# Moving the group-norm weight and bonus step of the final routing stage from the Vector engine to GpSimd for all batches after the first

A Trainium2 kernel in raw Bass, reviewed for correctness before it was run.

## The reference

~~~python
import numpy as np
import jax
import jax.numpy as jnp
def _softmax(x, axis=-1):
    return jax.nn.softmax(x, axis=axis)
def _gelu(x):
    return jax.nn.gelu(x, approximate=True)
def _silu(x):
    return jax.nn.silu(x)
def _sigmoid(x):
    return jax.nn.sigmoid(x)
def _layernorm(x, axis=-1, eps=1e-05):
    m = jnp.mean(x, axis=axis, keepdims=True)
    v = jnp.var(x, axis=axis, keepdims=True)
    return (x - m) / jnp.sqrt(v + eps)
def _scatter_add(tgt, idx, src, axis=0):
    return tgt.at[idx].add(src)
def _segment_sum(src, seg, n):
    return jax.ops.segment_sum(src, seg, n)
kernel_name = 'mk_hybrid_d1_jaxref_r4_6315c4'
def setup_inputs(seed: int=0):
    np.random.seed(seed)
    _w = jnp.asarray
    def _L0_attn_a_setup():
        import jax, jax.numpy as jnp
        import numpy as np
        import math
        B, S, H, NH = (2, 512, 256, 16)
        DK = H // NH
        key = jax.random.key(seed)
        k1, k2, k3 = jax.random.split(key, 3)
        scale = 1.0 / math.sqrt(H)
        return {'x': jax.random.normal(k1, (B, S, H), dtype=jnp.float32), 'w_attn': jax.random.normal(k2, (H, 3 * H), dtype=jnp.float32) * scale, 'b_attn': jnp.zeros((3 * H,), dtype=jnp.float32), 'w_proj': jax.random.normal(k3, (H, H), dtype=jnp.float32) * scale, 'b_proj': jnp.zeros((H,), dtype=jnp.float32)}
    _L0_attn_a_in = _L0_attn_a_setup()
    def _L0_attn_b_setup():
        import jax, jax.numpy as jnp
        import numpy as np
        B, T, C, H = (2, 512, 256, 16)
        D = C // H
        RW, RA, RG = (64, 64, 128)
        EPS = 1e-05
        def _rwkv7_scan(r, log_w, k, v, a, b):
            Bn, Tn, Hn, Dn = r.shape
            def step(S, xs):
                r_t, w_t, k_t, v_t, a_t, b_t = xs
                sa = jnp.einsum('bhij,bhj->bhi', S, a_t)
                S = S * jnp.exp(w_t)[:, :, None, :] + sa[..., None] * b_t[:, :, None, :] + v_t[..., None] * k_t[:, :, None, :]
                o_t = jnp.einsum('bhij,bhj->bhi', S, r_t)
                return (S, o_t)
            S0 = jnp.zeros((Bn, Hn, Dn, Dn), r.dtype)
            xs = tuple((jnp.swapaxes(x, 0, 1) for x in (r, log_w, k, v, a, b)))
            _, o = jax.lax.scan(step, S0, xs)
            return jnp.swapaxes(o, 0, 1)
        key = jax.random.key(seed)
        ks = iter(jax.random.split(key, 40))
        n = lambda s, sc=0.02: jax.random.normal(next(ks), s, jnp.float32) * sc
        u = lambda s: jax.random.uniform(next(ks), s, jnp.float32)
        return dict(hidden_states=jax.random.normal(next(ks), (B, T, C), jnp.float32), x_r=u((C,)), x_w=u((C,)), x_k=u((C,)), x_v=u((C,)), x_a=u((C,)), x_g=u((C,)), k_k=u((C,)), k_a=u((C,)), r_k=n((H, D), 0.1), W_r=n((C, C)), W_k=n((C, C)), W_v=n((C, C)), W_o=n((C, C)), w_lora_a=n((C, RW)), w_lora_b=n((RW, C)), w_lora_bias=n((C,), 0.1), a_lora_a=n((C, RA)), a_lora_b=n((RA, C)), a_lora_bias=jnp.zeros((C,), jnp.float32), g_lora_a=n((C, RG)), g_lora_b=n((RG, C)), g_lora_bias=jnp.zeros((C,), jnp.float32), gn_weight=jnp.ones((C,), jnp.float32), gn_bias=jnp.zeros((C,), jnp.float32))
    _L0_attn_b_in = _L0_attn_b_setup()
    def _L0_ffn_setup():
        import jax, jax.numpy as jnp
        import numpy as np
        B, L, H, E, I = (4, 512, 256, 8, 1024)
        S = B * L
        CAP_FACTOR_EVAL = 2.0
        MIN_CAP = 4
        _cap = int(np.floor(CAP_FACTOR_EVAL * S / E))
        _cap += _cap % 2
        CAPACITY = max(_cap, MIN_CAP)
        def _layer_norm(x, g, b, eps=1e-05):
            mu = x.mean(-1, keepdims=True)
            var = ((x - mu) ** 2).mean(-1, keepdims=True)
            return (x - mu) * jax.lax.rsqrt(var + eps) * g + b
        key = jax.random.key(seed)
        ks = jax.random.split(key, 8)
        gate_std = float(np.sqrt(0.1 / H))
        return {'inputs': jax.random.normal(ks[0], (B, L, H), jnp.float32), 'gate_weight': jax.random.normal(ks[1], (E, H), jnp.float32) * gate_std, 'ln_gamma': jnp.ones((H,), jnp.float32), 'ln_beta': jnp.zeros((H,), jnp.float32), 'wi': jax.random.normal(ks[2], (E, H, I), jnp.float32) * float(1.0 / np.sqrt(H)), 'wo': jax.random.normal(ks[3], (E, I, H), jnp.float32) * float(1.0 / np.sqrt(I)), 'conf_w1': jax.random.normal(ks[4], (H // 2, H), jnp.float32) * float(np.sqrt(2.0 / (H + H // 2))), 'conf_b1': -jnp.ones((H // 2,), jnp.float32), 'conf_w2': jax.random.normal(ks[5], (1, H // 2), jnp.float32) * float(np.sqrt(2.0 / (1 + H // 2))), 'conf_b2': -jnp.ones((1,), jnp.float32), 'comp_w': jax.random.normal(ks[6], (1, H), jnp.float32) * float(1.0 / np.sqrt(H)), 'comp_b': jnp.zeros((1,), jnp.float32)}
    _L0_ffn_in = _L0_ffn_setup()
    _d = {'L0_attn_a_x': _L0_attn_a_in['x'], 'L0_attn_a_w_attn': _L0_attn_a_in['w_attn'], 'L0_attn_a_b_attn': _L0_attn_a_in['b_attn'], 'L0_attn_a_w_proj': _L0_attn_a_in['w_proj'], 'L0_attn_a_b_proj': _L0_attn_a_in['b_proj'], 'L0_attn_b_x_r': _L0_attn_b_in['x_r'], 'L0_attn_b_x_w': _L0_attn_b_in['x_w'], 'L0_attn_b_x_k': _L0_attn_b_in['x_k'], 'L0_attn_b_x_v': _L0_attn_b_in['x_v'], 'L0_attn_b_x_a': _L0_attn_b_in['x_a'], 'L0_attn_b_x_g': _L0_attn_b_in['x_g'], 'L0_attn_b_k_k': _L0_attn_b_in['k_k'], 'L0_attn_b_k_a': _L0_attn_b_in['k_a'], 'L0_attn_b_r_k': _L0_attn_b_in['r_k'], 'L0_attn_b_W_r': _L0_attn_b_in['W_r'], 'L0_attn_b_W_k': _L0_attn_b_in['W_k'], 'L0_attn_b_W_v': _L0_attn_b_in['W_v'], 'L0_attn_b_W_o': _L0_attn_b_in['W_o'], 'L0_attn_b_w_lora_a': _L0_attn_b_in['w_lora_a'], 'L0_attn_b_w_lora_b': _L0_attn_b_in['w_lora_b'], 'L0_attn_b_w_lora_bias': _L0_attn_b_in['w_lora_bias'], 'L0_attn_b_a_lora_a': _L0_attn_b_in['a_lora_a'], 'L0_attn_b_a_lora_b': _L0_attn_b_in['a_lora_b'], 'L0_attn_b_a_lora_bias': _L0_attn_b_in['a_lora_bias'], 'L0_attn_b_g_lora_a': _L0_attn_b_in['g_lora_a'], 'L0_attn_b_g_lora_b': _L0_attn_b_in['g_lora_b'], 'L0_attn_b_g_lora_bias': _L0_attn_b_in['g_lora_bias'], 'L0_attn_b_gn_weight': _L0_attn_b_in['gn_weight'], 'L0_attn_b_gn_bias': _L0_attn_b_in['gn_bias'], 'L0_ffn_gate_weight': _L0_ffn_in['gate_weight'], 'L0_ffn_ln_gamma': _L0_ffn_in['ln_gamma'], 'L0_ffn_ln_beta': _L0_ffn_in['ln_beta'], 'L0_ffn_wi': _L0_ffn_in['wi'], 'L0_ffn_wo': _L0_ffn_in['wo'], 'L0_ffn_conf_w1': _L0_ffn_in['conf_w1'], 'L0_ffn_conf_b1': _L0_ffn_in['conf_b1'], 'L0_ffn_conf_w2': _L0_ffn_in['conf_w2'], 'L0_ffn_conf_b2': _L0_ffn_in['conf_b2'], 'L0_ffn_comp_w': _L0_ffn_in['comp_w'], 'L0_ffn_comp_b': _L0_ffn_in['comp_b']}
    _x0 = _d['L0_attn_a_x']
    _d['L0_attn_a_x'] = jax.random.normal(jax.random.fold_in(jax.random.key(seed), 1), (8, 1024, 256), dtype=_x0.dtype)
    del _x0
    return _d
def reference(L0_attn_a_x, L0_attn_a_w_attn, L0_attn_a_b_attn, L0_attn_a_w_proj, L0_attn_a_b_proj, L0_attn_b_x_r, L0_attn_b_x_w, L0_attn_b_x_k, L0_attn_b_x_v, L0_attn_b_x_a, L0_attn_b_x_g, L0_attn_b_k_k, L0_attn_b_k_a, L0_attn_b_r_k, L0_attn_b_W_r, L0_attn_b_W_k, L0_attn_b_W_v, L0_attn_b_W_o, L0_attn_b_w_lora_a, L0_attn_b_w_lora_b, L0_attn_b_w_lora_bias, L0_attn_b_a_lora_a, L0_attn_b_a_lora_b, L0_attn_b_a_lora_bias, L0_attn_b_g_lora_a, L0_attn_b_g_lora_b, L0_attn_b_g_lora_bias, L0_attn_b_gn_weight, L0_attn_b_gn_bias, L0_ffn_gate_weight, L0_ffn_ln_gamma, L0_ffn_ln_beta, L0_ffn_wi, L0_ffn_wo, L0_ffn_conf_w1, L0_ffn_conf_b1, L0_ffn_conf_w2, L0_ffn_conf_b2, L0_ffn_comp_w, L0_ffn_comp_b):
    def _L0_attn_a_ref(x, w_attn, b_attn, w_proj, b_proj):
        import jax, jax.numpy as jnp
        import numpy as np
        import math
        B, S, H, NH = (2, 512, 256, 16)
        DK = H // NH
        bs, seq_len, hidden = x.shape
        qkv = x @ w_attn + b_attn
        q, k, v = jnp.split(qkv, 3, axis=-1)
        def heads(t):
            return t.reshape(bs, seq_len, NH, DK).transpose(0, 2, 1, 3)
        q, k, v = (heads(q), heads(k), heads(v))
        scores = jnp.einsum('bhqd,bhkd->bhqk', q, k) / math.sqrt(DK)
        causal = jnp.tril(jnp.ones((seq_len, seq_len), dtype=bool))
        scores = jnp.where(causal[None, None], scores, -jnp.inf)
        attn = jax.nn.softmax(scores, axis=-1)
        out = jnp.einsum('bhqk,bhkd->bhqd', attn, v)
        out = out.transpose(0, 2, 1, 3).reshape(bs, seq_len, hidden)
        return out @ w_proj + b_proj
    def _L0_attn_b_ref(hidden_states, x_r, x_w, x_k, x_v, x_a, x_g, k_k, k_a, r_k, W_r, W_k, W_v, W_o, w_lora_a, w_lora_b, w_lora_bias, a_lora_a, a_lora_b, a_lora_bias, g_lora_a, g_lora_b, g_lora_bias, gn_weight, gn_bias):
        import jax, jax.numpy as jnp
        import numpy as np
        B, T, C, H = (2, 512, 256, 16)
        D = C // H
        RW, RA, RG = (64, 64, 128)
        EPS = 1e-05
        def _rwkv7_scan(r, log_w, k, v, a, b):
            Bn, Tn, Hn, Dn = r.shape
            def step(S, xs):
                r_t, w_t, k_t, v_t, a_t, b_t = xs
                sa = jnp.einsum('bhij,bhj->bhi', S, a_t)
                S = S * jnp.exp(w_t)[:, :, None, :] + sa[..., None] * b_t[:, :, None, :] + v_t[..., None] * k_t[:, :, None, :]
                o_t = jnp.einsum('bhij,bhj->bhi', S, r_t)
                return (S, o_t)
            S0 = jnp.zeros((Bn, Hn, Dn, Dn), r.dtype)
            xs = tuple((jnp.swapaxes(x, 0, 1) for x in (r, log_w, k, v, a, b)))
            _, o = jax.lax.scan(step, S0, xs)
            return jnp.swapaxes(o, 0, 1)
        Bn, Tn, Cn = hidden_states.shape
        shifted = jnp.concatenate([jnp.zeros_like(hidden_states[:, :1]), hidden_states[:, :-1]], axis=1)
        delta = shifted - hidden_states
        xr = hidden_states + delta * x_r
        xw = hidden_states + delta * x_w
        xk = hidden_states + delta * x_k
        xv = hidden_states + delta * x_v
        xa = hidden_states + delta * x_a
        r = xr @ W_r
        log_w = -jax.nn.softplus(-(jnp.tanh(xw @ w_lora_a) @ w_lora_b + w_lora_bias)) - 0.5
        k = xk @ W_k
        v = xv @ W_v
        a = jax.nn.sigmoid(xa @ a_lora_a @ a_lora_b + a_lora_bias)
        g = jax.nn.sigmoid(r @ g_lora_a) @ g_lora_b + g_lora_bias
        kk = (k * k_k).reshape(Bn, Tn, H, D)
        kk = kk / jnp.maximum(jnp.linalg.norm(kk, axis=-1, keepdims=True), 1e-12)
        k = k * (1.0 + (a - 1.0) * k_a)
        rh = r.reshape(Bn, Tn, H, D)
        wh = log_w.reshape(Bn, Tn, H, D)
        kh = k.reshape(Bn, Tn, H, D)
        vh = v.reshape(Bn, Tn, H, D)
        ah = a.reshape(Bn, Tn, H, D)
        o = _rwkv7_scan(rh, wh, kh, vh, -kk, kk * ah)
        mu = o.mean(-1, keepdims=True)
        var = ((o - mu) ** 2).mean(-1, keepdims=True)
        o_flat = ((o - mu) * jax.lax.rsqrt(var + EPS)).reshape(Bn, Tn, C) * gn_weight + gn_bias
        bonus = ((rh * kh * r_k).sum(-1, keepdims=True) * vh).reshape(Bn, Tn, C)
        o_flat = o_flat + bonus
        return o_flat * g @ W_o
    def _L0_ffn_ref(inputs, gate_weight, ln_gamma, ln_beta, wi, wo, conf_w1, conf_b1, conf_w2, conf_b2, comp_w, comp_b):
        import jax, jax.numpy as jnp
        import numpy as np
        B, L, H, E, I = (4, 512, 256, 8, 1024)
        S = B * L
        CAP_FACTOR_EVAL = 2.0
        MIN_CAP = 4
        _cap = int(np.floor(CAP_FACTOR_EVAL * S / E))
        _cap += _cap % 2
        CAPACITY = max(_cap, MIN_CAP)
        def _layer_norm(x, g, b, eps=1e-05):
            mu = x.mean(-1, keepdims=True)
            var = ((x - mu) ** 2).mean(-1, keepdims=True)
            return (x - mu) * jax.lax.rsqrt(var + eps) * g + b
        tokens = inputs.reshape(-1, H)
        residual = tokens
        tokens = _layer_norm(tokens, ln_gamma, ln_beta)
        complexity_score = jax.nn.sigmoid(tokens @ comp_w.T + comp_b).mean()
        hdn = jax.nn.relu(tokens @ conf_w1.T + conf_b1)
        confidence_score = jax.nn.sigmoid(hdn @ conf_w2.T + conf_b2).mean()
        logits = tokens.astype(jnp.float32) @ gate_weight.astype(jnp.float32).T
        probs = jax.nn.softmax(logits, axis=-1)
        top1 = jnp.argmax(logits, axis=-1)
        onehot = jax.nn.one_hot(top1, E, dtype=jnp.int32)
        rank_e = jnp.cumsum(onehot, axis=0) - onehot
        rank = jnp.sum(rank_e * onehot, axis=-1)
        keep = rank < CAPACITY
        weight = jnp.take_along_axis(probs, top1[:, None], axis=-1)[:, 0]
        weight = (weight * keep).astype(tokens.dtype)
        slot = jnp.where(keep, rank, 0)
        dispatch = jnp.zeros((E, CAPACITY, H), tokens.dtype)
        dispatch = dispatch.at[top1, slot].add(tokens * keep[:, None])
        h = jax.nn.gelu(jnp.einsum('ech,ehi->eci', dispatch, wi), approximate=False)
        expert_out = jnp.einsum('eci,eih->ech', h, wo)
        combined = weight[:, None] * expert_out[top1, slot]
        out = (residual + combined).reshape(inputs.shape)
        return out
    x = L0_attn_a_x
    x = x + _L0_attn_a_ref(_layernorm(x, axis=-1), L0_attn_a_w_attn, L0_attn_a_b_attn, L0_attn_a_w_proj, L0_attn_a_b_proj)
    x = x + _L0_ffn_ref(_layernorm(x, axis=-1), L0_ffn_gate_weight, L0_ffn_ln_gamma, L0_ffn_ln_beta, L0_ffn_wi, L0_ffn_wo, L0_ffn_conf_w1, L0_ffn_conf_b1, L0_ffn_conf_w2, L0_ffn_conf_b2, L0_ffn_comp_w, L0_ffn_comp_b)
    x = x + _L0_attn_b_ref(_layernorm(x, axis=-1), L0_attn_b_x_r, L0_attn_b_x_w, L0_attn_b_x_k, L0_attn_b_x_v, L0_attn_b_x_a, L0_attn_b_x_g, L0_attn_b_k_k, L0_attn_b_k_a, L0_attn_b_r_k, L0_attn_b_W_r, L0_attn_b_W_k, L0_attn_b_W_v, L0_attn_b_W_o, L0_attn_b_w_lora_a, L0_attn_b_w_lora_b, L0_attn_b_w_lora_bias, L0_attn_b_a_lora_a, L0_attn_b_a_lora_b, L0_attn_b_a_lora_bias, L0_attn_b_g_lora_a, L0_attn_b_g_lora_b, L0_attn_b_g_lora_bias, L0_attn_b_gn_weight, L0_attn_b_gn_bias)
    x = x + _L0_ffn_ref(_layernorm(x, axis=-1), L0_ffn_gate_weight, L0_ffn_ln_gamma, L0_ffn_ln_beta, L0_ffn_wi, L0_ffn_wo, L0_ffn_conf_w1, L0_ffn_conf_b1, L0_ffn_conf_w2, L0_ffn_conf_b2, L0_ffn_comp_w, L0_ffn_comp_b)
    return x
_drawn_inputs = setup_inputs
def setup_inputs(seed=0):
    import zlib
    import numpy as np
    out = dict(_drawn_inputs(seed))
    spreads = {'L0_attn_a_b_attn': (0.0, 0.1),
     'L0_attn_a_b_proj': (0.0, 0.1),
     'L0_attn_b_a_lora_bias': (0.0, 0.8),
     'L0_attn_b_g_lora_bias': (0.0, 0.48),
     'L0_attn_b_gn_weight': (1.0, 0.6),
     'L0_attn_b_gn_bias': (0.0, 0.8),
     'L0_ffn_ln_gamma': (1.0, 0.2),
     'L0_ffn_ln_beta': (0.0, 0.1),
     'L0_ffn_conf_b1': (-1.0, 0.2)}
    factors = {'L0_attn_b_x_r': 3.625,
     'L0_attn_b_x_w': 8.0,
     'L0_attn_b_x_k': 3.83,
     'L0_attn_b_x_v': 4.246,
     'L0_attn_b_x_a': 8.0,
     'L0_attn_b_k_k': 8.0,
     'L0_attn_b_k_a': 7.696,
     'L0_attn_b_r_k': 8.0,
     'L0_attn_b_w_lora_a': 8.0,
     'L0_attn_b_w_lora_b': 8.0,
     'L0_attn_b_w_lora_bias': 8.0,
     'L0_attn_b_a_lora_a': 8.0,
     'L0_attn_b_a_lora_b': 8.0,
     'L0_attn_b_g_lora_a': 8.0,
     'L0_attn_b_g_lora_b': 2.883}
    for name, (base, spread) in spreads.items():
        noise = np.random.default_rng([zlib.crc32(name.encode()), seed]).standard_normal(out[name].shape)
        drawn = base * np.exp(spread * noise) if base else spread * noise
        out[name] = jnp.asarray(drawn.astype(out[name].dtype))
    for name, factor in factors.items():
        out[name] = (out[name] * factor).astype(out[name].dtype)
    return out
~~~

## The kernel before

This version passed the check below.

Parts that the change does not touch are left out, as marked.

~~~python
from collections import namedtuple
from contextlib import ExitStack, contextmanager
import numpy as np
import concourse.bass as bass
from concourse import mybir
F32 = mybir.dt.float32
BF16 = mybir.dt.bfloat16
I32 = mybir.dt.int32
U32 = mybir.dt.uint32
ALU = mybir.AluOpType
ACT = mybir.ActivationFunctionType
AX = mybir.AxisListType
P = 128
BATCH, T, C = 8, 1024, 256
TILES = T // P
NT = BATCH * TILES
KC = C // P
HEADS, D = 16, 16
GROUP = 4
PAD = 32
BANK = 512
SLOTS = 6
LN_EPS = 1e-5
MASKED = -1e30
# ... lines 25 to 38 left out
def semaphores(nc, prefix):
    made = []
    def sem(name, start=1):
        made.append(nc.alloc_semaphore(name=prefix + name))
# ... lines 43 to 48 left out
GROUPS = HEADS // GROUP
HALF_TILES = TILES // 2
HALF_HEADS = HEADS // 2
QK_ORDER = (0, 2, 1, 3)
# ... lines 53 to 77 left out
OF_GROUP = len(maxima(0, 0))
OF_BATCH = GROUPS * OF_GROUP
LEAD = 18
def attention_plan():
# ... lines 82 to 137 left out
    for b in range(BATCH):
        for g in range(GROUPS):
            for kt in range(TILES):
                jobs = weights(b, g, kt)
                due = values_of(b, g, kt - 1) if kt else []
                for n, job in enumerate(jobs):
# ... lines 144 to 146 left out
                    plan += extra.pop(at, [])
                    if due and n >= len(jobs) // 2:
                        plan.append(due.pop(0))
                        if kt == HALF_TILES and not due:
                            plan.append(("copy_out", (b, g, 0)))
                    if kt == HALF_TILES + 1 and n == 0:
                        plan.append(("turn_out", (b, g, 0)))
                    at += 1
# ... lines 155 to 158 left out
SLOT_USER = {"turn_x": "act", "project_qk": "act", "project_v": "dve", "maxima": "dve", "turn_max": "act",
             "weights": "act", "turn_out": "dve", "turn_o": "act", "project_o": "dve"}
ATTENTION_RINGS = {"act": (0, 1, 2), "dve": (3, 4, 5)}
class Plan:
    def __init__(self, jobs, users, rings):
        slots = 1 + max(s for ring in rings.values() for s in ring)
        self.uses, self.place, self.jobs = [0] * slots, {}, []
        taken = {ring: 0 for ring in rings.values()}
        for stage, what in jobs:
            if stage.lstrip("+") in users:
                ring = rings[users[stage.lstrip("+")]]
                s = ring[taken[ring] % len(ring)]
                taken[ring] += 1
                self.place[stage, what] = (s, self.uses[s])
                self.jobs.append((stage, what, s, self.uses[s]))
                self.uses[s] += 1
            else:
                self.jobs.append((stage, what, None, None))
class Slots:
# ... lines 178 to 183 left out
    def wait_read(self, eng, *uses, alone=False):
        latest = {}
        for job in uses:
            s, use = self.plan.place[job]
            latest[s] = max(latest.get(s, 0), use + 1)
        for s, use in latest.items():
# ... lines 190 to 192 left out
def attention(nc, x_in, w_attn, b_attn, w_proj, b_proj, parts_dram, x_out, slots_drams):
    plan = Plan(attention_plan(), SLOT_USER, ATTENTION_RINGS)
    with ExitStack() as ctx:
        def sb(name, shape, dt=F32):
            return ctx.enter_context(nc.sbuf_tensor("at_" + name, shape, dt))
        sem = ctx.enter_context(semaphores(nc, "at_"))
        slot = [ctx.enter_context(nc.psum_tensor(f"at_slot{s}", [P, BANK], F32)) for s in range(SLOTS)]
        values = ctx.enter_context(nc.psum_tensor("at_values", [P, T], F32))
# ... lines 201 to 227 left out
        NPROB = 2 * GROUP
# ... lines 229 to 266 left out
        STACK_DMAS = 6
# ... lines 268 to 399 left out
        def _(pe):
            pe.wait_ge(consts, 1 + 5)
            pe.wait_ge(w_qkv_in, 1 + 16 * 2)
            for stage, what, s, use in plan.jobs:
# ... lines 404 to 429 left out
                elif stage == "maxima":
                    b, h, n, qt, chunk, tiles = what
                    if h % GROUP == 0 and qt == TILES - 1 and chunk == 0:
                        pe.wait_ge(stacked[h // GROUP], 1 + (b + 1) * 16 * STACK_DMAS)
                    by_head = ps[:, 0:n * tiles * P].rearrange("p (n k) -> p n k", n=n)
# ... lines 435 to 450 left out
                elif stage == "weights":
                    b, h, n, kt, half, tiles = what
                    if h % GROUP == 0 and kt == 0 and half == 0:
                        pe.wait_ge(padded, 1 + 2 + GROUPS)
                        pe.wait_ge(max_stacked, 1 + (b * GROUPS + h // GROUP + 1) * 16)
# ... lines 456 to 563 left out
        def _(dve):
# ... lines 565 to 567 left out
            for stage, what, s, use in plan.jobs:
# ... lines 569 to 620 left out
                if stage == "project_v":
                    b, quarter = what
                    if b == 0 and quarter == 0:
                        dve.wait_ge(padded, 1 + 2)
                        dve.wait_ge(w_in, 1 + 16 * 3)
# ... lines 626 to 653 left out
EXPERTS, HIDDEN, CAPACITY = 8, 1024, 512
KEPT = EXPERTS * CAPACITY
HC = HIDDEN // P
ST = CAPACITY // P
ROW = C + 2
WEIGHT_COL, TOKEN_COL = C, C + 1
NOBODY = NT * P
Shared = namedtuple("Shared", "ident gamma_c beta_c gate_w gamma beta slots_dram x_out consts load_weights")
Feed = namedtuple("Feed", "o_in gate_in bonus_in gn_weight gn_bias w_o")
def route_alone(nc, x_in, shared, sb, psum, sem):
    ident, gamma_c, beta_c, gate_w, gamma, beta, slots_dram, x_out, consts, load_weights = shared
    with ExitStack() as ctx:
        XBUFS = 3
        TBUFS = 4
# ... lines 668 to 699 left out
        over = sb("over", [P, TILES], ctx=ctx)
        place = sb("place", [P, TILES], ctx=ctx)
        send_to = [sb(f"send_to{j}", [P, TILES], I32, ctx=ctx) for j in range(TBUFS)]
        ps_turn = [psum(ctx, f"turn{k}", [P, T]) for k in range(KC)]
# ... lines 704 to 731 left out
        OF_BATCH = 16 * TILES
# ... lines 733 to 856 left out
        def _(dve):
# ... lines 858 to 919 left out
            def route(b):
# ... lines 921 to 925 left out
                own.up(dve.tensor_scalar(over[:], rank[:], float(CAPACITY), float(KEPT), ALU.is_ge, ALU.mult))
                own.up(dve.scalar_tensor_tensor(out=place[:], in0=first[:], scalar=-float(CAPACITY), in1=rank[:],
                                                op0=ALU.mult, op1=ALU.add))
                own.done()
                dve.scalar_tensor_tensor(out=send_to[b % TBUFS][:], in0=over[:], scalar=float(KEPT), in1=place[:],
                                         op0=ALU.add, op1=ALU.add).then_inc(routed, 1)
            dve.wait_ge(loaded, 1 + 64)
# ... lines 933 to 948 left out
FINISH_SLOTS = 6
FINISH_USER = {"y_turn": "dve", "y_out": "dve", "r_turn": "act"}
def finish_plan():
    def of(stage, b):
        return [(stage, b)] if 0 <= b < BATCH else []
    def parts(stage, b):
# ... lines 955 to 958 left out
        return [(stage, (b, c, half)) for half in range(2) for c in range(KC)]
    plan = of("weigh_o", 0)
    for b in range(BATCH + 2):
        plan += of("weigh", b - 2) + parts("y_turn", b) + of("count", b - 2) + parts("r_turn", b - 1) + of("weigh_o", b + 1)
        plan += of("place", b - 2) + parts("y_out", b) + of("gate", b - 1) + of("stats", b)
        plan += of("choose", b - 1) + of("affine", b)
    return plan
def finish_and_route(nc, x_in, feed, shared, sb, psum, sem):
    ident, gamma_c, beta_c, gate_w, gamma, beta, slots_dram, x_out, consts, load_weights = shared
    plan = Plan(finish_plan(), FINISH_USER, dict.fromkeys(("act", "dve"), tuple(range(FINISH_SLOTS))))
    with ExitStack() as ctx:
        XBUFS = 3
        TBUFS = 4
        x = [sb(f"x{j}", [P, TILES, C], ctx=ctx) for j in range(XBUFS)]
        o = [sb(f"o{j}", [P, TILES, C], ctx=ctx) for j in range(2)]
        og = [sb(f"og{j}", [P, KC, T], ctx=ctx) for j in range(2)]
        bonus = [sb(f"bonus{j}", [P, TILES, C], ctx=ctx) for j in range(2)]
        tok = [sb(f"tok{j}", [P, TILES, ROW], ctx=ctx) for j in range(TBUFS)]
        base = [sb(f"base{j}", [P, TILES, C], ctx=ctx) for j in range(2)]
        y_turned = sb("y_turned", [P, KC, T], ctx=ctx)
        turned = sb("turned", [P, KC, T], ctx=ctx)
        w = sb("w_o", [P, KC, C], ctx=ctx)
        wide_w = sb("wide_w", [P, C], ctx=ctx)
        norm_b = sb("norm_b", [P, KC], ctx=ctx)
        gate = sb("gate", [P, KC, EXPERTS], ctx=ctx)
        gate_scaled = sb("gate_scaled", [P, KC, EXPERTS], ctx=ctx)
        beta_rep = sb("beta_rep", [P, KC, P], ctx=ctx)
        gate_bias = sb("gate_bias", [P, EXPERTS], ctx=ctx)
        stats = sb("stats", [P, TILES, 6], ctx=ctx)
        mean_var = sb("mean_var", [P, TILES, 2], ctx=ctx)
        roots = sb("roots", [P, 2, TILES], ctx=ctx)
        std = sb("std", [P, 2, TILES], ctx=ctx)
        scale = [sb(f"scale{j}", [P, 2, TILES], ctx=ctx) for j in range(2)]
        shift = [sb(f"shift{j}", [P, TILES], ctx=ctx) for j in range(2)]
        base_scale = [sb(f"base_scale{j}", [P, TILES], ctx=ctx) for j in range(2)]
        logits = sb("logits", [P, TILES, EXPERTS], ctx=ctx)
        work = sb("work", [P, TILES, EXPERTS], ctx=ctx)
        exps = [sb(f"exps{j}", [P, TILES, EXPERTS], ctx=ctx) for j in range(2)]
        onehot = sb("onehot", [P, TILES, EXPERTS], BF16, ctx=ctx)
        taken = sb("taken", [P, EXPERTS], ctx=ctx)
        earlier = sb("earlier", [P, EXPERTS], ctx=ctx)
        earlier_bf = sb("earlier_bf", [P, EXPERTS], BF16, ctx=ctx)
        mine = sb("mine", [P, TILES, EXPERTS], ctx=ctx)
        before = sb("before", [P, P], BF16, ctx=ctx)
        ones = sb("ones", [P, P], BF16, ctx=ctx)
        order = sb("order", [P, EXPERTS], ctx=ctx)
        order_int = sb("order_int", [P, EXPERTS], I32, ctx=ctx)
        token_id = sb("token_id", [P, NT], I32, ctx=ctx)
        tops = sb("tops", [P, TILES], ctx=ctx)
        first = sb("first", [P, TILES], ctx=ctx)
        total = sb("total", [P, TILES], ctx=ctx)
        rank = sb("rank", [P, TILES], ctx=ctx)
        over = sb("over", [P, TILES], ctx=ctx)
        place = sb("place", [P, TILES], ctx=ctx)
        send_to = [sb(f"send_to{j}", [P, TILES], I32, ctx=ctx) for j in range(TBUFS)]
        slot = [psum(ctx, f"slot{s}", [P, BANK]) for s in range(FINISH_SLOTS)]
        ps_gate = psum(ctx, "ps_gate", [P, TILES, EXPERTS])
        ps_counts = psum(ctx, "ps_counts", [P, TILES + 1, EXPERTS])
        ps_rank, ps_bias = ps_counts[:, 0:TILES, :], ps_counts[:, TILES, :]
        norm_in = sem("norm_in")
        out_in = sem("out_in")
        loaded = sem("loaded")
        in_ready = [sem(f"in_ready{k}") for k in range(2)]
        x_loaded = [sem(f"x_loaded{j}") for j in range(XBUFS)]
        filled = [sem(f"filled{s}") for s in range(FINISH_SLOTS)]
        emptied = [sem(f"emptied{s}") for s in range(FINISH_SLOTS)]
        chain = sem("chain")
        weighed_o = sem("weighed_o")
        gate_made = sem("gate_made")
        var_ready = sem("var_ready")
        std_ready = sem("std_ready")
        affine_ready = sem("affine_ready")
        tok_ready = sem("tok_ready")
        base_ready = sem("base_ready")
        base_stored = [sem(f"base_stored{j}") for j in range(2)]
        gate_ready = sem("gate_ready")
        bias_made = sem("bias_made")
        logits_ready = sem("logits_ready")
        shifted = sem("shifted")
        exp_ready = sem("exp_ready")
        onehot_ready = sem("onehot_ready")
        counts_ready = sem("counts_ready")
        routed = sem("routed")
        weighed = sem("weighed")
        named = sem("named")
        sent = [sem(f"sent{j}", start=0) for j in range(TBUFS)]
        nc.all_engine_barrier()
        block = ctx.enter_context(nc.Block())
        slots = Slots(plan, [0] * FINISH_SLOTS, filled, emptied)
        OF_BATCH = 16 * TILES
        CONSTS = 8
        def y_turns(b):
            return [("y_turn", (b, c, half)) for half in range(2) for c in range(KC)]
        @block.sync
        def _(sp):
            def rows(ap, b):
                return ap[b * TILES:(b + 1) * TILES].rearrange("n p c -> p n c")
            def load_outputs(b):
                k = b % 2
                for dst, src in ((o, feed.o_in), (bonus, feed.bonus_in)):
                    sp.dma_start(dst[k][:], rows(src, b)).then_inc(in_ready[k], 16)
                sp.dma_start(og[k][:], feed.gate_in[b].rearrange("k p t -> p k t")).then_inc(in_ready[k], 16)
            def load_x(b):
                sp.dma_start(x[b % XBUFS][:], rows(x_in, b)).then_inc(x_loaded[b % XBUFS], 16)
            sp.dma_start(wide_w[:], spread(feed.gn_weight)).then_inc(norm_in, 16)
            sp.dma_start(norm_b[:], feed.gn_bias.rearrange("(k p) -> p k", p=P)).then_inc(norm_in, 16)
            load_outputs(0)
            sp.dma_start(w[:], feed.w_o.rearrange("(k p) n -> p k n", p=P)).then_inc(out_in, 16)
            load_x(0)
            sp.dma_start(gamma_c[:], gamma.rearrange("(k p) -> p k", p=P)).then_inc(loaded, 16)
            sp.dma_start(beta_c[:], beta.rearrange("(k p) -> p k", p=P)).then_inc(loaded, 16)
            for k in range(KC):
                sp.dma_start(gate[:, k, :], gate_w[:, k * P:(k + 1) * P].rearrange("e p -> p e")).then_inc(loaded, 16)
            load_outputs(1)
            load_x(1)
            load_x(2)
            for b in range(BATCH):
                if b + 2 < BATCH:
                    slots.wait_read(sp, *y_turns(b), alone=True)
                    load_outputs(b + 2)
                sp.wait_ge(base_ready, 1 + b + 1)
                sp.nop(nofuse=True)
                sp.dma_start(rows(x_out, b), base[b % 2][:]).then_inc(base_stored[b % 2], 16)
                if b + XBUFS < BATCH:
                    sp.wait_ge(tok_ready, 1 + b + 1)
                    sp.nop(nofuse=True)
                    load_x(b + XBUFS)
                if b == BATCH - 3:
                    for k in range(2):
                        load_weights(sp, k, k)
            for j in range(2):
                sp.wait_ge(base_stored[j], 1 + 16 * BATCH // 2)
        @block.gpsimd
        def _(pool):
            own = Tally(pool, consts)
            own.up(pool.memset(ident[:], 0.0))
            own.up(pool.memset(before[:], 1.0))
            own.up(pool.memset(ones[:], 1.0))
            own.up(pool.iota(order_int[:], pattern=[[-1, EXPERTS]], base=EXPERTS, channel_multiplier=0))
            own.up(pool.iota(token_id[:], pattern=[[P, NT]], base=0, channel_multiplier=1))
            own.done()
            own.up(pool.affine_select(out=ident[:], in_=ident[:], compare_op=ALU.not_equal, fill=1.0, base=0,
                                      pattern=[[-1, P]], channel_multiplier=1))
            own.up(pool.affine_select(out=before[:], in_=before[:], compare_op=ALU.is_gt, fill=0.0, base=0,
                                      pattern=[[1, P]], channel_multiplier=-1))
            own.up(pool.tensor_copy(order[:], order_int[:]))
            own.done()
            assert own.n == CONSTS
            for stage, what, s, use in plan.jobs:
                if stage == "place":
                    b = what
                    j = b % TBUFS
                    if b >= TBUFS:
                        pool.wait_ge(sent[j], OF_BATCH * (b // TBUFS))
                    pool.tensor_copy(tok[j][:, :, TOKEN_COL].bitcast(I32), token_id[:, b * TILES:(b + 1) * TILES])\
                        .then_inc(named, 1)
                    pool.wait_ge(named, 1 + b + 1)
                    pool.wait_ge(tok_ready, 1 + b + 1)
                    pool.wait_ge(routed, 1 + b + 1)
                    pool.wait_ge(weighed, 1 + b + 1)
                    for t in range(TILES):
                        pool.indirect_dma_start(
                            out=slots_dram,
                            out_offset=bass.IndirectOffsetOnAxis(ap=send_to[j][:, t:t + 1].bitcast(U32), axis=0),
                            in_=tok[j][:, t, :], in_offset=None, bounds_check=KEPT - 1, oob_is_err=False)\
                            .then_inc(sent[j], 16)
            for j in range(TBUFS):
                pool.wait_ge(sent[j], OF_BATCH * len(range(j, BATCH, TBUFS)))
        @block.tensor
        def _(pe):
            pe.wait_ge(consts, 1 + CONSTS)
            for stage, what, s, use in plan.jobs:
                if s is not None:
                    ps = slot[s]
                    slots.wait_empty(pe, s, use)
                if stage == "y_turn":
                    b, c, half = what
                    if (c, half) == (0, 0):
                        pe.wait_ge(weighed_o, 1 + b + 1)
                    for n in range(HALF_TILES):
                        last = pe.transpose(ps[:, n * P:(n + 1) * P],
                                            o[b % 2][:, half * HALF_TILES + n, c * P:(c + 1) * P], ident[:])
                elif stage == "y_out":
                    b, quarter = what
                    if (b, quarter) == (0, 0):
                        pe.wait_ge(out_in, 1 + 16)
                    if quarter in (0, 2):
                        slots.wait_read(pe, *[("y_turn", (b, c, quarter // 2)) for c in range(KC)])
                    for n in range(2):
                        t = 2 * quarter + n
                        for c in range(KC):
                            last = pe.matmul(ps[:, n * C:(n + 1) * C], y_turned[:, c, t * P:(t + 1) * P], w[:, c, :],
                                             start=(c == 0), stop=(c == KC - 1))
                elif stage == "r_turn":
                    b, c, half = what
                    if (c, half) == (0, 0):
# ... lines 1155 to 1187 left out
        def _(act):
            for stage, what, s, use in plan.jobs:
# ... lines 1190 to 1195 left out
                elif stage == "r_turn":
                    b, c, half = what
                    slots.wait_filled(act, s, use)
                    if b and (c, half) == (0, 0):
                        act.wait_ge(gate_ready, 1 + b)
                    act.activation(turned[:, c, half * BANK:(half + 1) * BANK], slot[s][:], ACT.Copy)\
# ... lines 1202 to 1216 left out
        def _(dve):
            own = Tally(dve, chain)
            wide = [P, TILES, EXPERTS]
            weight_wide = wide_w[:].unsqueeze(1).broadcast_to([P, TILES, C])
            def weigh_o(b):
                k = b % 2
                dve.wait_ge(in_ready[k], 1 + 48 * (b // 2 + 1))
                own.link(dve.tensor_tensor(o[k][:], o[k][:], weight_wide, ALU.mult))
                dve.tensor_tensor(o[k][:], o[k][:], bonus[k][:], ALU.add).then_inc(weighed_o, 1)
            def gate_y(b, c, half, s, use):
                slots.wait_filled(dve, s, use)
                if b and (c, half) == (0, 0):
                    slots.wait_read(dve, *[("y_out", (b - 1, q)) for q in range(4)])
                columns = slice(half * BANK, (half + 1) * BANK)
# ... lines 1231 to 1267 left out
                last.then_inc(tok_ready, 1)
            def choose(b):
                if b == 0:
                    dve.wait_ge(bias_made, 1 + 1)
                    own.link(dve.tensor_copy(gate_bias[:], ps_bias))
                dve.wait_ge(gate_ready, 1 + b + 1)
                if b:
                    dve.wait_ge(exp_ready, 1 + b)
                dve.tensor_tensor(logits[:], ps_gate[:],
                                  gate_bias[:].unsqueeze(1).broadcast_to(wide), ALU.add).then_inc(logits_ready, 1)
                dve.wait_ge(logits_ready, 1 + b + 1)
                own.link(dve.tensor_reduce(tops[:], logits[:], AX.X, ALU.max))
                tops_wide = tops[:].unsqueeze(2).broadcast_to(wide)
                dve.tensor_tensor(work[:], logits[:], tops_wide, ALU.subtract).then_inc(shifted, 1)
                own.link(dve.tensor_tensor(mine[:], logits[:], tops_wide, ALU.is_equal))
                own.link(dve.tensor_tensor(mine[:], mine[:], order[:].unsqueeze(1).broadcast_to(wide), ALU.mult))
                own.link(dve.tensor_reduce(first[:], mine[:], AX.X, ALU.max))
                if b:
                    own.up(dve.tensor_tensor(earlier[:], earlier[:], taken[:], ALU.add))
                else:
                    own.up(dve.memset(earlier[:], 0.0))
                own.done()
                own.up(dve.tensor_copy(earlier_bf[:], earlier[:]))
                dve.tensor_tensor(onehot[:], mine[:], first[:].unsqueeze(2).broadcast_to(wide), ALU.is_equal)\
                   .then_inc(onehot_ready, 1)
                dve.wait_ge(onehot_ready, 1 + b + 1)
                own.up(dve.tensor_reduce(taken[:], onehot[:].rearrange("p t e -> p e t"), AX.X, ALU.add))
            def weight_of(b):
                dve.wait_ge(exp_ready, 1 + b + 1)
                if b >= TBUFS:
                    dve.wait_ge(sent[b % TBUFS], OF_BATCH * (b // TBUFS))
                own.link(dve.tensor_reduce(total[:], exps[b % 2][:], AX.X, ALU.add))
                dve.reciprocal(tok[b % TBUFS][:, :, WEIGHT_COL], total[:]).then_inc(weighed, 1)
            def route(b):
                dve.wait_ge(counts_ready, 1 + b + 1)
                own.link(dve.tensor_tensor(mine[:], ps_rank, onehot[:], ALU.mult))
                own.link(dve.tensor_reduce(rank[:], mine[:], AX.X, ALU.add))
                own.up(dve.tensor_scalar(over[:], rank[:], float(CAPACITY), float(KEPT), ALU.is_ge, ALU.mult))
                own.up(dve.scalar_tensor_tensor(out=place[:], in0=first[:], scalar=-float(CAPACITY), in1=rank[:],
                                                op0=ALU.mult, op1=ALU.add))
                own.done()
                dve.scalar_tensor_tensor(out=send_to[b % TBUFS][:], in0=over[:], scalar=float(KEPT), in1=place[:],
                                         op0=ALU.add, op1=ALU.add).then_inc(routed, 1)
            dve.wait_ge(norm_in, 1 + 32)
            for stage, what, s, use in plan.jobs:
                if stage == "weigh_o":
                    weigh_o(what)
                    if what == 0:
                        dve.wait_ge(loaded, 1 + 64)
                        dve.wait_ge(consts, 1 + CONSTS)
                        for k in range(KC):
                            own.up(dve.tensor_scalar(gate_scaled[:, k, :], gate[:, k, :], gamma_c[:, k:k + 1], None,
                                                     ALU.mult))
                            last = dve.tensor_copy(beta_rep[:, k, :], beta_c[:, k:k + 1].broadcast_to([P, P]))
                        last.then_inc(gate_made, 1)
                elif stage == "y_turn":
                    gate_y(*what, s, use)
                elif stage == "y_out":
                    add_x(*what, s, use)
                elif stage == "stats":
                    statistics(what)
                elif stage == "place":
                    weight_of(what)
                    route(what)
                elif stage == "affine":
                    normalise(what)
                elif stage == "choose":
                    choose(what)
def mixture(nc, n, x_in, gate_w, gamma, beta, w_in, w_out, slots_dram, x_out, feed=None):
    with ExitStack() as outer:
        def sb(name, shape, dt=F32, ctx=outer):
            return ctx.enter_context(nc.sbuf_tensor(f"f{n}_{name}", shape, dt))
        def psum(ctx, name, shape, dt=F32):
            return ctx.enter_context(nc.psum_tensor(f"f{n}_{name}", shape, dt))
        sem = outer.enter_context(semaphores(nc, f"f{n}_"))
        outer.enter_context(nc.allow_non_contiguous_dma(reason="weights by channel"))
        ident = sb("ident", [P, P])
        gamma_c = sb("gamma_c", [P, KC])
        beta_c = sb("beta_c", [P, KC])
        up_w = [sb(f"up_w{k}", [P, KC, HIDDEN]) for k in range(2)]
        down_w = [sb(f"down_w{k}", [P, HC, C]) for k in range(2)]
        consts = sem("consts")
        weights_in = [sem(f"weights_in{k}") for k in range(2)]
        token_rows = x_out.rearrange("n p c -> (n p) c")
        def load_weights(eng, e, k):
            eng.dma_start(up_w[k][:], w_in[bass.ds(e, 1)].rearrange("a (k p) n -> (a p) k n", p=P))\
               .then_inc(weights_in[k], 16)
            eng.dma_start(down_w[k][:], w_out[bass.ds(e, 1)].rearrange("a (k p) n -> (a p) k n", p=P))\
               .then_inc(weights_in[k], 16)
        shared = Shared(ident, gamma_c, beta_c, gate_w, gamma, beta, slots_dram, x_out, consts, load_weights)
        if feed is not None:
            finish_and_route(nc, x_in, feed, shared, sb, psum, sem)
        else:
            route_alone(nc, x_in, shared, sb, psum, sem)
        with ExitStack() as ctx:
# ... lines 1363 to 1376 left out
            RES_FIRST = 1 + 2
# ... lines 1378 to 1382 left out
            TURNS = EXPERTS // 2
            OF_EXPERT = 16 * ST
# ... lines 1385 to 1444 left out
            def _(dve):
# ... lines 1446 to 1451 left out
                def part(turn, last_turn):
                    for k in range(2):
                        if not (last_turn and k):
                            take_cols(turn * 2 + k + 1, 1 - k)
                        dve.wait_ge(fetched[k], (turn + 1) * OF_EXPERT)
# ... lines 1457 to 1470 left out
            def _(pe):
# ... lines 1472 to 1479 left out
                def part(turn, last_turn):
                    for k in range(2):
# ... lines 1482 to 1484 left out
                        for pair in range(HC // 2):
# ... lines 1486 to 1494 left out
                            last.then_inc(hid_made, 1)
                        if not (last_turn and k):
                            turn_rows(e + 1, turn + k, 1 - k)
                        pe.wait_ge(hid_ready, 1 + (e + 1) * (HC // 2))
# ... lines 1499 to 1510 left out
FIELDS = 6
FA, FW, FR, FB, FK, FV = range(FIELDS)
PACK = FIELDS * D
SPAN = 16
PAIRS = SPAN // 2
STATE = D * D
RING = 4
TURN_SPANS = 4
def recurrence(nc, packed, o_out):
    with ExitStack() as ctx:
        def sb(name, shape, dt=F32):
            return ctx.enter_context(nc.sbuf_tensor("sc_" + name, shape, dt))
        def psum(name, shape):
            return ctx.enter_context(nc.psum_tensor("sc_" + name, shape, F32))
# ... lines 1525 to 1546 left out
        HALF = STATE // 2
        HD = D // 2
# ... lines 1549 to 1555 left out
        NSPANS = T // SPAN
        COPIES = PAIRS // 2
        OPS = 10
        READY = 8
        SUMMED = (1, 3)
        SUMMED_HALVES = ()
        AHEAD = READY + 2 + len(SUMMED_HALVES)
        A0, L1, R0, D1, K0, A1, L0, R1, D0, K1 = range(1, OPS + 1)
        BEHIND = 5
# ... lines 1565 to 1587 left out
        BY_ACT = NSPANS - 3
# ... lines 1589 to 1732 left out
        def _(dve):
# ... lines 1734 to 1792 left out
            def part(g, i, m):
                for pair in range(PAIRS):
# ... lines 1795 to 1813 left out
                    rank_one(g, m, pair, 1, 0)
                    if pair == 1 and g >= 4:
                        invert(g - 4)
                    if pair == PAIRS - 1:
# ... lines 1818 to 1832 left out
        def _(act):
# ... lines 1834 to 1884 left out
            def part(*at):
# ... lines 1886 to 1888 left out
                for n in range(COPIES):
                    bring(*at, n)
                    if n == 1 and ahead:
                        copy_firsts(*ahead)
                    if n == 0 and of_means:
                        copy_o(g - 3)
                    elif n == 1 and of_means:
                        square(g - 3)
                    elif n == 2 and of_means:
                        root(g - 3)
                    elif n == 3 and of_norm:
                        normalise(g - 4)
            spans(part)
# ... lines 1902 to 1905 left out
        def _(pe):
            pe.wait_ge(consts, 1 + 4)
            def add_outers(g, i, m, n, h):
                if h == 0 and n in (0, PAIRS // 2):
                    of_halves = (1 + (0 in SUMMED_HALVES), 2 + len(SUMMED_HALVES))
                    pe.wait_ge(pre, 1 + g * AHEAD + READY + of_halves[n // (PAIRS // 2)])
                q = g * PAIRS + n
                pe.wait_ge(chain, CHAIN + 1 + max(0, q * OPS + D1 if h else (q - 1) * OPS + D0))
                summed = n // (PAIRS // 2) in SUMMED_HALVES and n % (PAIRS // 2) in SUMMED
                for s in range(1 if summed else 2):
                    pe.matmul(added[h][:, 0:HALF], ident[:],
# ... lines 1917 to 1959 left out
RW, RG = 64, 128
MIXES = ("r", "w", "a", "v", "k")
PREPARE_SLOTS = 4
PREPARE_USER = {"turn_x": "act", "turn_w": "act", "fold": "act", "r": "act", "w_inner": "act", "g_inner": "act", "w": "act",
# ... lines 1964 to 1967 left out
def prepare_turn(ahead):
    jobs = [("r", 0), ("mix", "v"), ("mix", "k"), ("+stats", 0), ("a_inner", 0), ("w_inner", 0), ("g_inner", 0), ("w", 0),
            ("a", 0), ("v", 0), ("+root", 0), ("k", 0), ("+affine", 0), ("key", 0), ("dots", 0), ("g", 0), ("k", 1),
            ("+mix", "r"), ("+mix", "a"), ("r", 1), ("+turn_x", 0), ("+turn_x", 1), ("w", 1), ("a", 1), ("v", 1), ("g", 1),
            ("+mix", "w"), ("key", 1), ("bonus", 0), ("bonus", 1), ("dots", 1)]
    return [job for job in jobs if ahead or job[0][0] != "+"]
def prepare(nc, x_in, mixes, k_k, k_a, r_k, weights, w_a, w_b, w_bias, a_a, a_b, a_bias, g_a, g_b, g_bias,
# ... lines 1975 to 1980 left out
    with ExitStack() as ctx:
        def sb(name, shape, dt=F32):
            return ctx.enter_context(nc.sbuf_tensor("pr_" + name, shape, dt))
        sem = ctx.enter_context(semaphores(nc, "pr_"))
        ctx.enter_context(nc.allow_non_contiguous_dma(reason="mixing columns"))
        slot = [ctx.enter_context(nc.psum_tensor(f"pr_slot{s}", [P, 2 * BANK], F32))
# ... lines 1987 to 2009 left out
        HW = HALF_TILES * C
# ... lines 2011 to 2019 left out
        dots = [sb(f"dots{h}", [P, HALF_TILES * HEADS]) for h in range(2)]
        bonus = [sb(f"bonus{h}", [P, HW]) for h in range(2)]
        loaded = sem("loaded")
        consts = sem("consts")
# ... lines 2024 to 2040 left out
        RR_FIRST = 1 + 4
# ... lines 2042 to 2047 left out
        N_LOADS = 3 + len(MIXES) + 6 + 6
# ... lines 2049 to 2054 left out
        START, TURN = 2 * TILES + 1 + KC, 2 * 5
# ... lines 2056 to 2062 left out
        def _(sp):
# ... lines 2064 to 2078 left out
            def store(slots, b, next_x):
# ... lines 2080 to 2093 left out
                for h in range(2):
# ... lines 2095 to 2097 left out
                    sp.dma_start(bonus_out[rows].rearrange("n p c -> p n c"),
                                 bonus[h][:].rearrange("p (n c) -> p n c", c=C)).then_inc(bonus_stored[h], 16)
            load_x(0)
            for dst, src in loads:
# ... lines 2102 to 2109 left out
        def _(pool):
# ... lines 2111 to 2121 left out
            def part(slots, b, f):
                for stage, what, s, use in slots.plan.jobs:
# ... lines 2124 to 2129 left out
                    elif stage == "key":
                        pool.wait_ge(key_ready, 1 + b * 2 + what + 1)
                        pool.wait_ge(rr_ready, RR_FIRST + b * 4 + 2 * what + 1)
                        pool.tensor_tensor(by_head(rr[what][:]), by_head(rr[what][:]), field(what, FK), ALU.mult)\
                            .then_inc(rr_ready, 1)
                    elif stage == "bonus":
                        pool.wait_ge(dots_ready, 1 + b * 2 + what + 1)
                        slots.wait_read(pool, ("v", what))
                        pool.wait_ge(bonus_stored[what], 1 + b * 16)
                        pool.tensor_tensor(by_head(bonus[what][:]), field(what, FV),
                                           dots[what][:].unsqueeze(2).broadcast_to([P, HALF_TILES * HEADS, D]),
                                           ALU.mult).then_inc(bonus_ready, 1)
# ... lines 2142 to 2271 left out
        def _(dve):
# ... lines 2273 to 2278 left out
            def mix(slots, m):
                reader = {"r": ("r", 1), "w": ("v", 1), "a": ("k", 1), "v": ("w_inner", 0), "k": ("a_inner", 0)}[m]
                if reader in slots.plan.place:
                    slots.wait_filled(dve, *slots.plan.place[reader])
                for k in range(KC):
                    ins = dve.scalar_tensor_tensor(out=mixed[m][:, k, :], in0=delta[:, k, :],
# ... lines 2285 to 2352 left out
def program(nc, a, out):
    def dram(name, shape):
        return nc.dram_tensor(name, shape, F32, kind="Internal").ap()
# ... lines 2356 to 2360 left out
    gate = dram("gate", (BATCH, KC, P, T))
    bonus, o = (dram(n, (NT, P, C)) for n in ("bonus", "o"))
    experts = (a["ffn_gate_weight"], a["ffn_ln_gamma"], a["ffn_ln_beta"], a["ffn_wi"], a["ffn_wo"])
    attention(nc, tiles(a["attn_a_x"]), a["attn_a_w_attn"], a["attn_a_b_attn"], a["attn_a_w_proj"],
              a["attn_a_b_proj"], nc.dram_tensor("parts", (2 * KC, 3, P, T), BF16, kind="Internal").ap(), x_attended, slots)
    mixture(nc, 0, x_attended, *experts, slots[0], x_mixed)
    rw = {k.removeprefix("attn_b_"): v for k, v in a.items() if k.startswith("attn_b_")}
    prepare(nc, x_mixed, {m: rw["x_" + m] for m in MIXES}, rw["k_k"], rw["k_a"], rw["r_k"].rearrange("h d -> (h d)"),
            {"r": rw["W_r"], "k": rw["W_k"], "v": rw["W_v"]}, rw["w_lora_a"], rw["w_lora_b"], rw["w_lora_bias"],
            rw["a_lora_a"], rw["a_lora_b"], rw["a_lora_bias"], rw["g_lora_a"], rw["g_lora_b"], rw["g_lora_bias"],
            packed, gate, bonus)
    recurrence(nc, packed.rearrange("(b n) p (h f) -> b (n p) h f", b=BATCH, h=HEADS),
               o.rearrange("(b n) p (h d) -> b (n p) h d", b=BATCH, h=HEADS))
    mixture(nc, 1, x_mixed, *experts, slots[1], tiles(out),
            Feed(o, gate, bonus, rw["gn_weight"], rw["gn_bias"], rw["W_o"]))
_INS = ["attn_a_x", "attn_a_w_attn", "attn_a_b_attn", "attn_a_w_proj", "attn_a_b_proj",
        "attn_b_x_r", "attn_b_x_w", "attn_b_x_k", "attn_b_x_v", "attn_b_x_a", "attn_b_k_k", "attn_b_k_a",
# ... lines 2378 to 2381 left out
def kernel(**inputs):
# ... lines 2383 to 2386 left out
    for name in _INS:
        array = np.ascontiguousarray(inputs["L0_" + name])
        arrays[f"in_{name}"] = array
        args[name] = nc.dram_tensor(f"in_{name}", array.shape, mybir.dt.from_np(array.dtype),
                                    kind="ExternalInput").ap()
    out = nc.dram_tensor("out_x", inputs["L0_attn_a_x"].shape, F32, kind="ExternalOutput").ap()
# ... lines 2393 to 2395 left out
~~~

## The change

In `finish_and_route`, the step that multiplies the recurrence output `o` by the group-norm weight and adds `bonus` now runs on GpSimd for batches 1 to 7, which frees the Vector engine for gating, normalisation and routing. Batch 0 stays on the Vector engine, where the pipeline starts. GpSimd waits for the norm weights and for the batch's loads, separates its two in-place operations with a new semaphore `multiplied`, and reports through the existing `weighed_o`, so TensorE's wait is unchanged.

~~~diff
--- before.py
+++ after.py
@@ -1023,8 +1023,9 @@
         filled = [sem(f"filled{s}") for s in range(FINISH_SLOTS)]
         emptied = [sem(f"emptied{s}") for s in range(FINISH_SLOTS)]
         chain = sem("chain")
         weighed_o = sem("weighed_o")
+        multiplied = sem("multiplied")
         gate_made = sem("gate_made")
         var_ready = sem("var_ready")
         std_ready = sem("std_ready")
         affine_ready = sem("affine_ready")
@@ -1103,10 +1104,18 @@
                                       pattern=[[1, P]], channel_multiplier=-1))
             own.up(pool.tensor_copy(order[:], order_int[:]))
             own.done()
             assert own.n == CONSTS
+            weight_wide = wide_w[:].unsqueeze(1).broadcast_to([P, TILES, C])
             for stage, what, s, use in plan.jobs:
-                if stage == "place":
+                if stage == "weigh_o" and what:
+                    k = what % 2
+                    pool.wait_ge(norm_in, 1 + 32)
+                    pool.wait_ge(in_ready[k], 1 + 48 * (what // 2 + 1))
+                    pool.tensor_tensor(o[k][:], o[k][:], weight_wide, ALU.mult).then_inc(multiplied, 1)
+                    pool.wait_ge(multiplied, 1 + what)
+                    pool.tensor_tensor(o[k][:], o[k][:], bonus[k][:], ALU.add).then_inc(weighed_o, 1)
+                elif stage == "place":
                     b = what
                     j = b % TBUFS
                     if b >= TBUFS:
                         pool.wait_ge(sent[j], OF_BATCH * (b // TBUFS))
@@ -1310,10 +1319,10 @@
                                          op0=ALU.add, op1=ALU.add).then_inc(routed, 1)
             dve.wait_ge(norm_in, 1 + 32)
             for stage, what, s, use in plan.jobs:
                 if stage == "weigh_o":
-                    weigh_o(what)
                     if what == 0:
+                        weigh_o(what)
                         dve.wait_ge(loaded, 1 + 64)
                         dve.wait_ge(consts, 1 + CONSTS)
                         for k in range(KC):
                             own.up(dve.tensor_scalar(gate_scaled[:, k, :], gate[:, k, :], gamma_c[:, k:k + 1], None,
~~~

## The check

The check is the build for the chip, then a run in the instruction-level simulator with its race detector on. The run must end, and the outputs must be finite and agree with the reference within bounds. The ways it can end:

A. it passes
B. a data race: two accesses to the same memory (SBUF, PSUM or DRAM) that nothing orders, a PSUM bank conflict among them
C. a semaphore race: a wait that different increments can meet, or an increment or clear that is not ordered with a wait and can change what the wait sees
D. deadlock or hang: instructions wait on each other for ever, whether the build finds the cycle, the simulator stops, or the run times out
E. NaN or inf turns up in an output or on the way
F. wrong values: finite, but they differ from the reference by more than the check allows
G. a read of memory that was never written or still holds another tile's data, or an access out of bounds
H. the build refuses the kernel: no space, an operand or instruction that the hardware rules do not allow, or a check of the builder such as low-precision accumulation
I. the chip stops the program with an error

## The review, before the run

**`weighed_o`, now incremented by two engines (least trust).** Before, the Vector engine made all eight increments in program order. Now it makes the one for batch 0, and GpSimd makes those for batches 1 to 7.

TensorE waits with `pe.wait_ge(weighed_o, 1 + b + 1)`. The semaphore starts at 1, so batch 0 needs 2, which is one increment from anyone.

GpSimd skips `weigh_o` 0 because of `and what`. Its first job is `weigh_o` 1, guarded only by `norm_in >= 33` and `in_ready[1] >= 49`. Both are fed by SP loads. `load_outputs(1)` is issued with no wait in front of it, after `load_outputs(0)`, `w`, `load_x(0)` and the small loads. Nothing makes it or GpSimd wait for the Vector engine's `weigh_o(0)`.

The two increments are therefore unordered. If GpSimd finishes batch 1 first, `weighed_o` is 2 and TensorE transposes `o[0]` while the Vector engine may still be writing it. The timing probably favours the Vector engine, since its loads come first and GpSimd is about twice as slow on two-input work. That is timing only, and a race detector that follows happens-before should object.

Later batches are sound. `weigh_o(2)` needs `in_ready[0] >= 97`. `load_outputs(2)` follows `slots.wait_read(sp, *y_turns(0), alone=True)`, which follows TensorE's first wait. The wait for batch 1 needs 3, so both early increments are required. From there on GpSimd alone increments.

**`multiplied`.** There is one increment per batch from 1. The wait `1 + what` is 2 for batch 1 and 8 for batch 7. It is exact, and it orders GpSimd's read after its own write.

**`in_ready`.** Three DMAs give 48 per use. For `what` = 1, 2, 3 the waits are 49, 97, 97 on `k` = 1, 0, 1. These are correct.

**`og`.** The Vector engine no longer waits on `in_ready` after batch 0, yet its gating still uses `og`. Order remains: loads, GpSimd's `in_ready` wait, `weighed_o`, TensorE's turn, then `slots.wait_filled(dve, s, use)`. For batch 0 the Vector engine waits itself.

**`o` and `bonus` reuse.** `load_outputs(b + 2)` waits until the `y_turn` slots of batch b have been read. That follows GpSimd's last access to both buffers. Safe.

**`wide_w`.** GpSimd waits for both increments of `norm_in` before reading it. Safe.

**Deadlock.** GpSimd runs `weigh_o` 1, 2, 3, then place 0, `weigh_o` 4, place 1, and so on.
- `weigh_o(b+1)` needs the loads that SP issues after `y_turn(b-1)` and after `tok_ready` of batch b-2. Both belong to earlier plan steps.
- `place(b-2)` needs the Vector engine past `y_turn(b)`, whose `weighed_o` GpSimd raised one step earlier.
- The reuse of `tok` with `TBUFS = 4` waits on a place two plan steps back for `affine`, and further back for `weight_of`.
- No cycle was found.

**Legality.** The operands are fp32 SBUF tensors of [128, 8, 256], the weight with a zero-step middle dimension. `prepare` already runs `pool.tensor_tensor` in place and with a broadcast operand. There is no PSUM operand, no new SBUF, and one more semaphore.

**Numerics.** The same fp32 multiply and add in the same order. The `own` tally still counts `CONSTS`, because the new operations bypass it.

The one suspicion that no line of code closes is the batch 0 wait. A detector might report it as a data race on `o[0]`, but the root is a wait that either of two increments can meet.

A 13%, B 9%, C 73%, D 2%, E 0.5%, F 1%, G 0.5%, H 0.5%, I 0.5%

Forecast: C

## The result

The version failed with a semaphore race.

~~~text
SemaphoreRace: Pool (I-54413) increments semaphore 124:f1_weighed_o from 2 to 3 and is not ordered after PE (I-54689)'s wait for it >= 2, which can be met by DVE (I-55662) (incremented it to 2) and also by this update: on hardware the wait may pass after either.
~~~

## The repair

A later version passed the same check. Against the failing version:

~~~diff
--- before.py
+++ after.py
@@ -1019,18 +1019,19 @@
         out_in = sem("out_in")
         loaded = sem("loaded")
         in_ready = [sem(f"in_ready{k}") for k in range(2)]
         x_loaded = [sem(f"x_loaded{j}") for j in range(XBUFS)]
         filled = [sem(f"filled{s}") for s in range(FINISH_SLOTS)]
         emptied = [sem(f"emptied{s}") for s in range(FINISH_SLOTS)]
         chain = sem("chain")
         weighed_o = sem("weighed_o")
         multiplied = sem("multiplied")
+        pool_weighed = sem("pool_weighed")
         gate_made = sem("gate_made")
         var_ready = sem("var_ready")
         std_ready = sem("std_ready")
         affine_ready = sem("affine_ready")
         tok_ready = sem("tok_ready")
         base_ready = sem("base_ready")
         base_stored = [sem(f"base_stored{j}") for j in range(2)]
         gate_ready = sem("gate_ready")
         bias_made = sem("bias_made")
@@ -1107,19 +1108,19 @@
             assert own.n == CONSTS
             weight_wide = wide_w[:].unsqueeze(1).broadcast_to([P, TILES, C])
             for stage, what, s, use in plan.jobs:
                 if stage == "weigh_o" and what:
                     k = what % 2
                     pool.wait_ge(norm_in, 1 + 32)
                     pool.wait_ge(in_ready[k], 1 + 48 * (what // 2 + 1))
                     pool.tensor_tensor(o[k][:], o[k][:], weight_wide, ALU.mult).then_inc(multiplied, 1)
                     pool.wait_ge(multiplied, 1 + what)
-                    pool.tensor_tensor(o[k][:], o[k][:], bonus[k][:], ALU.add).then_inc(weighed_o, 1)
+                    pool.tensor_tensor(o[k][:], o[k][:], bonus[k][:], ALU.add).then_inc(pool_weighed, 1)
                 elif stage == "place":
                     b = what
                     j = b % TBUFS
                     if b >= TBUFS:
                         pool.wait_ge(sent[j], OF_BATCH * (b // TBUFS))
                     pool.tensor_copy(tok[j][:, :, TOKEN_COL].bitcast(I32), token_id[:, b * TILES:(b + 1) * TILES])\
                         .then_inc(named, 1)
                     pool.wait_ge(named, 1 + b + 1)
                     pool.wait_ge(tok_ready, 1 + b + 1)
@@ -1137,19 +1138,22 @@
         def _(pe):
             pe.wait_ge(consts, 1 + CONSTS)
             for stage, what, s, use in plan.jobs:
                 if s is not None:
                     ps = slot[s]
                     slots.wait_empty(pe, s, use)
                 if stage == "y_turn":
                     b, c, half = what
                     if (c, half) == (0, 0):
-                        pe.wait_ge(weighed_o, 1 + b + 1)
+                        if b:
+                            pe.wait_ge(pool_weighed, 1 + b)
+                        else:
+                            pe.wait_ge(weighed_o, 1 + 1)
                     for n in range(HALF_TILES):
                         last = pe.transpose(ps[:, n * P:(n + 1) * P],
                                             o[b % 2][:, half * HALF_TILES + n, c * P:(c + 1) * P], ident[:])
                 elif stage == "y_out":
                     b, quarter = what
                     if (b, quarter) == (0, 0):
                         pe.wait_ge(out_in, 1 + 16)
                     if quarter in (0, 2):
                         slots.wait_read(pe, *[("y_turn", (b, c, quarter // 2)) for c in range(KC)])
~~~

## Which parts matter

Each of these was run through the same check:

- only the part of the repair at lines 1028 to 1028 (from `gate_made = sem("gate_made")`) of the failing version: failed with a semaphore race, as before
- the repair without its part at lines 1116 to 1116 (from `pool.tensor_tensor(o[k][:], o[k][:], bonus[k][:], ALU.add).then_inc(we`) of the failing version: failed with a semaphore race, as before
- the repair without its part at lines 1146 to 1146 (from `pe.wait_ge(weighed_o, 1 + b + 1)`) of the failing version: deadlocked ("DeadlockException: Deadlock detected! / simulate(): machine quiescent with 52 timeline(s) still parked — deadlock: /   core 0 I-54303: parked on SemWait { wait: SyncWait { sync_type: semaphore, id: 119, ant_name: Some("f1_emptied2"), wait_mode: sem_ge_imm, wait_value: Some(3), wait_reg: None }, receive_overhead_ns: 0 }")

## Why

**The fault.** One semaphore, `weighed_o`, now has two producers that nothing orders against each other. Batch 0 stays on the Vector engine: `if what == 0:` then `weigh_o(what)`, ending in `.then_inc(weighed_o, 1)`. Batches 1 to 7 move to GpSimd, whose add also ends in `.then_inc(weighed_o, 1)`. TensorE still counts with `pe.wait_ge(weighed_o, 1 + b + 1)`.

**The arithmetic.** `def sem(name, start=1)` starts the count at 1. For b = 0 TensorE waits for 2, one increment from any engine. GpSimd's first pass through the new branch is batch 1, guarded by `norm_in` and by `in_ready[1]` at 49. SP issues `load_outputs(1)` with no wait before it, so this work can finish before or after `weigh_o(0)`.

In the simulated run the Vector engine came first (1 to 2). The Vector engine increments only once, so the reported step from 2 to 3 is GpSimd's first, batch 1. The message says it is not ordered after TensorE's wait for `>= 2`, which either update can meet. In the other order TensorE transposes `o[0]` while the Vector engine may still be rewriting it.

Later batches add no second fault. GpSimd's batch 2 needs `load_outputs(2)`, which waits for the batch 0 `y_turn` slots to be read. The Vector engine reads them after its own `weigh_o(0)`.

**The repair.** It gives each producer its own semaphore.
- `pool_weighed = sem("pool_weighed")` alone failed with the same race. It only supplies the name.
- `.then_inc(pool_weighed, 1)` takes GpSimd off `weighed_o`. Without it, TensorE's batch 0 wait still shared `weighed_o` with GpSimd, and the run failed as before.
- `pe.wait_ge(pool_weighed, 1 + b)` for b > 0, with `pe.wait_ge(weighed_o, 1 + 1)` for b = 0, moves the waits to match. Without it the run deadlocked.

In that deadlocked version, TensorE in code order passes batch 0's `y_turn` and later reaches batch 1's, which waits for `weighed_o` at 3. The Vector engine's only increment comes at the start of its job loop, and GpSimd now raises `pool_weighed`. The count therefore stays at 2: an increment is missing, and the engines form no cycle by themselves.

The printed waiter is on `f1_emptied2` at 3. Batch 0 takes slots 0 to 3 for `y_turn` and 4, 5, 0, 1 for four `y_out` quarters, so batch 1's first `y_turn` is slot 2's second use. SP waits for that slot to be read before loading batch 3. The Vector engine would read it only after TensorE fills it. The number 3 fits SP's wait, but the message names no engine and the body of `wait_read` is left out.

**Cure or silence.** It cures the fault. After the repair `weighed_o` has one increment in all, and `pool_weighed` counts one engine's increments in program order, so each wait names the batch it needs. The `multiplied` semaphore, the operands and the arithmetic have nothing to do with the fault; the repair keeps them.

**Not settled.** No run shows the bad order or a wrong output. A single semaphore with GpSimd made to wait before its batch 1 increment was not run.

## On a chip

Yes, it could do harm: if GpSimd finishes batch 1 first, TensorE can pass its batch 0 wait before the Vector engine is done and transpose an unweighted or half-written `o[0]`, giving wrong values with nothing in the wait to catch it. This rests on the code, on the tool's words "on hardware the wait may pass after either", and on the Trainium skill's architecture overview, which says that engines run in parallel and synchronise only through semaphores. How often that order would occur is not shown; batch 0's loads are issued first and the skill's GpSimd reference rates that engine about half as fast on two-input work, so it may be rare.

## The review in hindsight

The review was right in both the cause and the letter. The deciding step was to ask what guards GpSimd's first increment: "Nothing makes it or GpSimd wait for the Vector engine's `weigh_o(0)`." It combined that with the start value of 1 to find that batch 0's wait is met by "one increment from anyone", which is what the tool reported.

It did not let the likely timing close the question, although the Vector engine did come first in the simulated run. It also separated this wait from the later ones by following `load_outputs(2)` back to the batch 0 `y_turn` slots, so it placed the fault at one trip. It weighed a data race on `o[0]` as the other possible report and put the root in the wait.

## What to carry to other kernels

When part of a loop's work moves to another engine, list every engine that increments each completion semaphore and ask, for each wait value, which increments could reach it first. When two producers are not ordered, a count that one of them could reach alone does not say whose trip is done; order the producers, or give each its own semaphore as this repair did. Move the increment and the wait together: here moving only the wait left the race, and moving only the increment deadlocked.
